# A change to a kernel

A Trainium2 kernel in raw Bass. Each change is traced through the code before it is run; then its result is given, and at the end why.

## The inputs

From the reference program:

~~~python
kernel_name = 'mk_perceiver_d2_seqx_r4_2e2080'
~~~

The reference program's inputs, by name, type and shape:

~~~text
x: float32 [1, 256, 512]
ctx_2048: float32 [1, 4096, 512]
L0_xattn_Wq: float32 [512, 512]
L0_xattn_Wk: float32 [512, 512]
L0_xattn_Wv: float32 [512, 512]
L0_attn_Wq: float32 [512, 512]
L0_attn_bq: float32 [512]
L0_attn_Bq: float32 [16, 512]
L0_attn_Aq: float32 [512, 16]
L0_attn_Wk: float32 [512, 512]
L0_attn_bk: float32 [512]
L0_attn_Bk: float32 [16, 512]
L0_attn_Ak: float32 [512, 16]
L0_attn_Wv: float32 [512, 512]
L0_attn_bv: float32 [512]
L0_attn_Bv: float32 [16, 512]
L0_attn_Av: float32 [512, 16]
L0_attn_Wo: float32 [512, 512]
L0_attn_bo: float32 [512]
L0_attn_Bo: float32 [16, 512]
L0_attn_Ao: float32 [512, 16]
L0_ffn_gate_w: float32 [16, 512]
L0_ffn_w_gate: float32 [16, 512, 352]
L0_ffn_w_up: float32 [16, 512, 352]
L0_ffn_w_down: float32 [16, 352, 512]
L0_ffn_ws_gate: float32 [512, 704]
L0_ffn_ws_up: float32 [512, 704]
L0_ffn_ws_down: float32 [704, 512]
L1_xattn_wq: float32 [512, 512]
L1_xattn_bq: float32 [512]
L1_xattn_wkv: float32 [1024, 512]
L1_xattn_bkv: float32 [1024]
L1_xattn_wp: float32 [512, 512]
L1_xattn_bp: float32 [512]
L1_attn_wq: float32 [512, 512]
L1_attn_wk: float32 [512, 128]
L1_attn_wv: float32 [512, 128]
L1_attn_wo: float32 [512, 512]
L1_ffn_wg: float32 [32, 512]
L1_ffn_w1: float32 [32, 512, 192]
L1_ffn_v1: float32 [32, 512, 192]
L1_ffn_w2: float32 [32, 192, 512]
~~~

## The kernel

This version passes the check below. Parts that the changes do not touch are left out, as marked.

~~~python
from contextlib import ExitStack
import concourse.bass as bass
import numpy as np
from concourse import mybir
F32 = mybir.dt.float32
F32R = mybir.dt.float32r
F16 = mybir.dt.float16
BF16 = mybir.dt.bfloat16
I32 = mybir.dt.int32
ALU = mybir.AluOpType
ACT = mybir.ActivationFunctionType
AX = mybir.AxisListType.X
P = 128
D = 512
NC = D // P
L = 256
NT = L // P
# ... lines 18 to 23 left out
def stage_setup(nc, ctx, A):
# ... lines 25 to 27 left out
    g.xnT = ctx.enter_context(nc.sbuf_tensor("x_norm_T", [P, NC, L], F32))
    g.ident = ctx.enter_context(nc.sbuf_tensor("ident", [P, P], F32))
    g.ident16 = ctx.enter_context(nc.sbuf_tensor("ident16", [P, P], F16))
    g.ones = ctx.enter_context(nc.sbuf_tensor("ones", [P, P], F32))
    g.zeros = ctx.enter_context(nc.sbuf_tensor("zeros", [P, 512], BF16))
# ... lines 33 to 37 left out
    g.psum = ctx.enter_context(nc.psum_tensor("psum", [P, 8, 512], F32))
    g.bank = [g.psum[:, i, :] for i in range(8)]
    g.norms = g.turns = 0
    g.x_added, g.step, g.rstd_ready, g.normed, g.turned, g.x1_w_turned, g.x1_w_copied = (
        ctx.enter_context(nc.semaphore("norm_" + n)) for n in ("x_added", "step", "rstd_ready", "normed", "turned",
# ... lines 43 to 167 left out
def stage_cross0(nc, g, A):
    with ExitStack() as ctx:
        def sb(name, shape, dt):
            return ctx.enter_context(nc.sbuf_tensor("x0_" + name, shape, dt))
        def sem(name):
            return ctx.enter_context(nc.semaphore("x0_" + name))
        HH, HP, HG = XH // 2, XH // 4, XH // 8
        HW = HH * XHD
        STEPS = 2 * MT
        SLOTS = 4
# ... lines 178 to 189 left out
        def load_half(sp, half):
            cols = slice(half * D, (half + 1) * D)
            for c in range(NC):
                sp.dma_start(w_raw[:, c, cols], A["x0_wkvT"][:, c, cols]).then_inc(w_loaded[half][c], 16)
# ... lines 194 to 216 left out
        probs = [sb("probs", [P, HG, 4 * L], F32), w_raw]
# ... lines 218 to 237 left out
        acc, s_bank, kv_bank, spare_bank = g.bank[0:2], g.bank[2:6], g.bank[6], g.bank[7]
# ... lines 239 to 250 left out
        with nc.Block() as block:
            @block.sync
            def _(sp):
                def turn(n, s, at):
                    sp.wait_ge(k_stacked, n + 1)
                    if at >= 2:
                        sp.wait_ge(scores_ready, 4 * n - 4)
# ... lines 258 to 273 left out
                def load_early(k):
                    for n in (2 * k, 2 * k + 1):
                        dst, src = ((g.x1_wq, "x1_wq"), (g.x1_wp, "x1_wp"))[n // NC]
                        sp.dma_start(dst[:, n % NC, :], A[src][:, n % NC, :]).then_inc(early_loaded[n], 16)
# ... lines 278 to 289 left out
            def _(pe):
# ... lines 291 to 306 left out
                def score(n, s, half, grp):
                    pe.wait_ge(probs_ready, 4 * n + grp + 1)
                    for b in range(2):
                        for a in range(2):
                            rows = slice(64 * a, 64 * a + 64)
                            last = pe.matmul(s_bank[2 * (grp % 2) + a][:, b * L:(b + 1) * L],
                                             keysT[rows, s % 2, 2 * grp + b, :],
                                             q_rows[rows, half * HP + 2 * grp + b, :], start=True, stop=True)
                    last.then_inc(scores_ready, 1)
                def weigh(n, s, grp):
                    pe.wait_ge(probs_ready, 4 * n + grp + 1 + 2)
                    for q in range(4):
                        at = (q % 2) * 2 * L + (q // 2) * L
                        last = pe.matmul(acc[grp // 2][32 * q:32 * q + XHD + 1, (grp % 2) * L:(grp % 2 + 1) * L],
                                         vals[:, s % 2, 4 * grp + q, :], probs[s % 2][:, grp, at:at + L],
                                         start=False, stop=False, skip_group_check=True)
                    last.then_inc(pv_done, 1)
# ... lines 324 to 349 left out
                def body(n, s, at):
                    half = half_of(at)
# ... lines 352 to 376 left out
            def _(act):
                def round_w(half, c):
                    act.wait_ge(w_loaded[half][c], 16)
                    cols = slice(half * D, (half + 1) * D)
                    act.activation(w_hi[:, c, cols], w_raw[:, c, cols], ACT.Copy).then_inc(w_rounded, 1)
                def take_keys(n, s, src):
                    act.wait_ge(k_projected, n + 1)
                    act.activation(sq[:, s % 2, :], src, ACT.Square).then_inc(k_squared, 1)
                    act.activation(k_raw[:, s, :], src, ACT.Copy).then_inc(k_copied, 1)
                def take_values(n, s, src):
                    act.wait_ge(v_projected, n + 1)
                    act.activation(vals[:, s % 2, :, 0:XHD], heads_of(src, XHD), ACT.Copy).then_inc(vals_ready, 1)
                act.sem_inc(probs_ready, 2)
# ... lines 390 to 400 left out
                for b in (0, 2):
                    act.wait_ge(q_turned, b + 1)
                    act.activation(q_rows[:, 4 * b:4 * b + 4, :].rearrange("p a n -> p (a n)"),
                                   (acc + s_bank[2:4])[b].bitcast(F16), ACT.Copy).then_inc(q_placed, 1)
                act.wait_ge(k_step, 1)
                take_keys(2, 2, k_part)
                def body(n, s, at):
                    def exps(grp):
                        act.wait_ge(scores_ready, 4 * n + grp + 1)
                        if at:
                            act.wait_ge(pv_done, 4 * n + grp - 3)
                        act.activation(probs[s % 2][:, grp, :],
                                       g.psum[:, 2 + 2 * (grp % 2):4 + 2 * (grp % 2), :].rearrange("p b n -> p (b n)"),
                                       ACT.Exp).then_inc(probs_ready, 1)
# ... lines 415 to 418 left out
                    if at == MT:
                        act.wait_ge(pv_done, 4 * MT + HG)
# ... lines 421 to 428 left out
                    if at + 1 < STEPS:
                        act.wait_ge(pv_done, 4 * n + HG)
# ... lines 431 to 433 left out
            def _(dve):
# ... lines 435 to 440 left out
                def split_w(half, c):
                    dve.wait_ge(w_rounded, NC * half + c + 1)
# ... lines 443 to 445 left out
                def norm_two(n):
# ... lines 447 to 451 left out
                    dve.tensor_scalar(ms[:, :], ss[:, :], 1.0 / XHD, RMS_EPS, ALU.mult, ALU.add).then_inc(k_step, 1)
                    dve.wait_ge(k_step, count + 2)
                    rsqrt(dve, rs[:, :], ms[:, :], rs_tmp[:, :], k_step, count + 2)
                def stack(n, s):
# ... lines 456 to 461 left out
                    dve.tensor_tensor(now[:, :, 0, :], raw3, scale, ALU.mult).then_inc(k_scaled, 1)
                    dve.tensor_tensor(k3, raw3, scale, ALU.mult).then_inc(k_scaled, 1)
# ... lines 464 to 468 left out
                dve.sem_inc(pv_done, HG)
# ... lines 470 to 483 left out
                for t in range(NT):
                    scale = q_rs[:, t * XH:(t + 1) * XH].unsqueeze(2).to_broadcast([P, XH, XHD])
                    raw3 = heads_of(s_bank[t], XHD)
                    dve.tensor_tensor(q_stack[:, t, :, 0, :], raw3, scale, ALU.mult).then_inc(q_step, 1)
                    dve.tensor_tensor(heads_of(qn[:, t, :], XHD), raw3, scale, ALU.mult).then_inc(q_step, 1)
# ... lines 489 to 499 left out
                for b in (1, 3):
                    dve.wait_ge(q_turned, b + 1)
                    dve.tensor_copy(q_rows[:, 4 * b:4 * b + 4, :].rearrange("p a n -> p (a n)"),
                                    (acc + s_bank[2:4])[b].bitcast(F16)).then_inc(q_placed, 1)
# ... lines 504 to 513 left out
                def body(n, s, at):
# ... lines 515 to 517 left out
                    if at == MT:
                        dve.wait_ge(pv_done, 4 * MT + HG)
                        dve.tensor_copy(oT[:, 2:4, :].rearrange("p a n -> p (a n)"), acc[1]).then_inc(acc_taken, 1)
# ... lines 521 to 530 left out
        with nc.Block() as block:
            @block.scalar
            def _(act):
                for b in range(2):
                    act.activation(oT[:, 4 + 2 * b:6 + 2 * b, :].rearrange("p a n -> p (a n)"), acc[b],
                                   ACT.Copy).then_inc(oT_ready, 1)
            @block.tensor
            def _(pe):
                for i in range(2):
                    for t in range(NT):
                        for grp in range(4 * i, 4 * i + 4):
                            if i and t == 0 and grp % 2 == 0:
                                pe.wait_ge(oT_ready, grp // 2 - 1)
                            last = pe.transpose(g.bank[4 + 2 * t + i][:, (grp % 4) * P:(grp % 4 + 1) * P],
                                                oT[:, grp, t * P:(t + 1) * P], g.ident[:, :])
                        last.then_inc(oT_turned, 1)
            @block.vector
            def _(dve):
# ... lines 549 to 553 left out
                for i in range(2):
                    for t in range(NT):
                        v = heads_of(g.bank[4 + 2 * t + i][:, :], 32)
                        dve.wait_ge(rsum_ready, 2 * i + t + 1)
                        dve.tensor_tensor(heads_of(o[:, t, i * L:(i + 1) * L], XHD), v[:, :, 0:XHD],
                                          rsum[:, t, 16 * i:16 * i + 16].unsqueeze(2).to_broadcast([P, 16, XHD]),
                                          ALU.mult).then_inc(o_ready, 1)
# ... lines 561 to 563 left out
def attention_core(nc, g, tag, pairs, scale, q_of, k_of, pv_of, mask, outT):
    LAG, TAKE_LAG, S_BANKS, SLOTS = 4, 2, 4, 5
    items = pairs * NT
    with ExitStack() as ctx:
        def sb(name, shape, dt):
            return ctx.enter_context(nc.sbuf_tensor(tag + name, shape, dt))
        def sem(name):
            return ctx.enter_context(nc.semaphore(tag + name))
        masked = sb("masked", [P, SLOTS, 2, L], F32) if mask is not None else None
        probs = sb("probs", [P, SLOTS, 2, L], F32)
        probsT = sb("probsT", [P, 2, NT, 2, L], F32)
        peak = sb("peak", [P, items, 2], F32)
# ... lines 576 to 578 left out
        (scores_ready, masked_ready, peak_ready, shift_ready, exps_ready, inverse_ready, probs_a_ready, probs_b_ready, turned,
         probsT_ready, pv_done) = (sem(n) for n in ("scores_ready", "masked_ready", "peak_ready", "shift_ready",
                                                    "exps_ready", "inverse_ready", "probs_a_ready", "probs_b_ready", "turned",
                                                    "probsT_ready", "pv_done"))
        with nc.Block() as block:
            @block.tensor
            def _(pe):
                def turn(i):
# ... lines 587 to 590 left out
                    for kt in range(NT):
                        for a in range(2):
                            n = kt * 2 + a
                            last = pe.transpose(g.bank[4 + i % 2][:, n * P:(n + 1) * P],
                                                probs[:, i % SLOTS, a, kt * P:(kt + 1) * P], g.ident[:, :])
                    last.then_inc(turned, 1)
                def values(p):
                    pe.wait_ge(probsT_ready, NT * p + NT)
                    for v, a, kt, o, start in pv_of(p):
                        last = pe.matmul(o, v, probsT[:, p % 2, kt, a, :], start=start, stop=True,
                                         skip_group_check=True)
                    last.then_inc(pv_done, 1)
                for i in range(items + LAG + 1):
                    if i < items:
                        if i >= S_BANKS:
                            pe.wait_ge(exps_ready, 2 * (i - S_BANKS) + 2)
                        pe.matmul(g.bank[i % S_BANKS][:, :], q_of(i // 2, i % 2), k_of(i // 2),
                                  start=True, stop=True).then_inc(scores_ready, 1)
# ... lines 609 to 614 left out
            def _(dve):
                def scores_of(i):
                    return g.bank[i % S_BANKS][:, :].rearrange("p (a k) -> p a k", a=2)
                def hide(i):
                    dve.wait_ge(scores_ready, i + 1)
# ... lines 620 to 624 left out
                def find_peak(i):
                    if mask is None:
                        dve.wait_ge(scores_ready, i + 1)
# ... lines 628 to 631 left out
                    dve.tensor_reduce(peak[:, i, :], s, AX, ALU.max).then_inc(peak_ready, 1)
                def find_shift(i):
                    dve.wait_ge(peak_ready, i + 1)
                    dve.tensor_scalar(shift[:, i, :], peak[:, i, :], -scale, None, ALU.mult).then_inc(shift_ready, 1)
# ... lines 636 to 638 left out
                def divide(i):
                    dve.wait_ge(inverse_ready, i + 1)
                    dve.tensor_scalar(probs[:, i % SLOTS, 1, :], probs[:, i % SLOTS, 1, :],
                                      inverse[:, i, 1:2], None, ALU.mult).then_inc(probs_b_ready, 1)
# ... lines 643 to 654 left out
                dve.wait_ge(pv_done, pairs)
                dve.tensor_copy(outT[:, 0:2, :].rearrange("p c n -> p (c n)"), g.bank[6][:, :])
            @block.gpsimd
            def _(pool):
                for i in range(items):
                    pool.wait_ge(inverse_ready, i + 1)
                    pool.tensor_scalar(probs[:, i % SLOTS, 0, :], probs[:, i % SLOTS, 0, :],
                                       inverse[:, i, 0:1], None, ALU.mult).then_inc(probs_a_ready, 1)
            @block.scalar
            def _(act):
                def exps(i):
# ... lines 666 to 668 left out
                    for a in range(2):
                        s = (masked[:, i % SLOTS, a, :] if mask is not None
                             else g.bank[i % S_BANKS][:, a * L:(a + 1) * L])
                        act.activation(probs[:, i % SLOTS, a, :], s, ACT.Exp, bias=shift[:, i, a:a + 1],
                                       scale=scale, accum_out=total[:, i, a:a + 1]).then_inc(exps_ready, 1)
                def take(i):
                    p, t = i // 2, i % 2
                    act.wait_ge(turned, i + 1)
                    if p >= 2:
                        act.wait_ge(pv_done, p - 1)
# ... lines 679 to 686 left out
                act.wait_ge(pv_done, pairs)
                act.activation(outT[:, 2:4, :].rearrange("p c n -> p (c n)"), g.bank[7][:, :], ACT.Copy)
A_H, A_HD, RANK, LORA = 16, 32, 16, 0.5
def stage_attn0(nc, g, A):
    with ExitStack() as ctx:
        def sb(name, shape, dt):
            return ctx.enter_context(nc.sbuf_tensor("a0_" + name, shape, dt))
        def sem(name):
            return ctx.enter_context(nc.semaphore("a0_" + name))
# ... lines 696 to 707 left out
        down_loaded, up_loaded, low_made, low_cleared, pad_cleared, q_done, k_done, v_done, lowo_made = (
            sem(n) for n in ("down_loaded", "up_loaded", "low_made", "low_cleared", "pad_cleared", "q_done",
                             "k_done", "v_done", "lowo_made"))
# ... lines 711 to 726 left out
        with ExitStack() as c1:
# ... lines 728 to 730 left out
            with nc.Block() as block:
# ... lines 732 to 753 left out
                def _(pe):
# ... lines 755 to 757 left out
                    for c in range(NC):
                        last = pe.matmul(g.bank[0][0:3 * 32, 0:L], down[:, c, 0:3, :].rearrange("p n r -> p (n r)"),
                                         g.xnT[:, c, :], start=(c == 0), stop=(c == NC - 1))
# ... lines 761 to 763 left out
                    for m in range(NC):
                        o = g.bank[6 + m // 2][:, (m % 2) * L:(m % 2 + 1) * L]
                        for c in range(NC):
                            pe.matmul(o, w[1][:, c, m * P:(m + 1) * P], g.xnT[:, c, :], start=(c == 0), stop=False,
                                      skip_group_check=True)
                        if m == 0:
                            pe.wait_ge(lowo_made, 3)
                        last = pe.matmul(o, up[low_rows(1), m * P:(m + 1) * P], low[low_rows(1), :], start=False,
                                         stop=True, skip_group_check=True)
                    last.then_inc(k_done, 1)
                    pe.wait_ge(x_split, 1)
                    for m in range(NC):
                        o = g.bank[4 + m // 2][:, (m % 2) * L:(m % 2 + 1) * L]
                        pe.matmul(o, up[low_rows(0), m * P:(m + 1) * P], low[low_rows(0), :], start=True, stop=False,
                                  skip_group_check=True)
# ... lines 779 to 784 left out
                    for t in range(NT):
# ... lines 786 to 790 left out
                        last = pe.matmul(g.bank[2 + t][:, :], low[low_rows(2), t * P:(t + 1) * P], up[low_rows(2), :],
                                         start=False, stop=True, skip_group_check=True)
                    last.then_inc(v_done, 1)
                @block.vector
                def _(dve):
# ... lines 796 to 802 left out
                    for n in range(3):
                        rows = slice(32 * n, 32 * n + RANK)
                        dve.tensor_scalar(low[rows, :], g.bank[0][rows, 0:L], LORA, None,
                                          ALU.mult).then_inc(lowo_made, 1)
                    dve.wait_ge(x_rounded, 1)
                    dve.tensor_tensor(x_lo[:, :, :], g.xnT[:, :, :], x_hi[:, :, :].bitcast(F32),
# ... lines 809 to 829 left out
                def _(act):
# ... lines 831 to 834 left out
                    act.activation(x_hi[:, :, :], g.xnT[:, :, :], ACT.Copy).then_inc(x_rounded, 1)
# ... lines 836 to 844 left out
                    act.wait_ge(v_done, 1)
# ... lines 846 to 857 left out
        low2, low2_made, out_done = sem("low2"), sem("low2_made"), sem("out_done")
        with nc.Block() as block:
            @block.tensor
            def _(pe):
                for c in range(NC):
                    last = pe.matmul(g.bank[0][0:RANK, 0:L], down[:, c, 3, 0:RANK], outT[:, c, :],
                                     start=(c == 0), stop=(c == NC - 1))
                last.then_inc(low2, 1)
                pe.wait_ge(w_loaded[3], 16)
                for t in range(NT):
                    for c in range(NC):
                        pe.matmul(g.bank[2 + t][:, :], outT[:, c, t * P:(t + 1) * P], w[3][:, c, :],
                                  start=(c == 0), stop=False)
                    pe.wait_ge(up_o_loaded, 16)
                    pe.wait_ge(low2_made, 1)
                    pe.matmul(g.bank[2 + t][:, :], low[low_rows(0), t * P:(t + 1) * P], up_o[:, :],
                              start=False, stop=True).then_inc(out_done, 1)
            @block.vector
            def _(dve):
                dve.wait_ge(low2, 1)
                dve.tensor_scalar(low[0:RANK, :], g.bank[0][0:RANK, 0:L], LORA, None,
                                  ALU.mult).then_inc(low2_made, 1)
                for t in range(NT):
                    dve.wait_ge(out_done, t + 1)
                    residual(dve, g, t, g.bank[2 + t][:, :])
B_H, B_HD, B_KV = 32, 16, 8
def stage_attn1(nc, g, A):
    with ExitStack() as ctx:
        def sb(name, shape, dt):
# ... lines 887 to 893 stand in the diff
        wv = sb("wv", [P, NC, B_KV * B_HD], F32)
        wo = sb("wo", [P, NC, D], F32)
        kT = sb("kT", [P, L], F32)
        q_pad = sb("q_pad", [P, B_KV, L], F32)
        k_pad = sb("k_pad", [P, B_KV, L], F32)
        v_pad = sb("v_pad", [P, NT, B_KV, 2 * B_HD], F32)
        ones_pad = sb("ones_pad", [P, 2, 2 * B_HD], F32)
        mask = sb("mask", [P, 2, P], F32)
# ... lines 902 to 919 stand in the diff
            sp.dma_start(wk[:, :, :], A["a1_wk"]).then_inc(wk_loaded, 16)
            sp.dma_start(wq[:, :, :], A["a1_wq"]).then_inc(wq_loaded, 16)
            sp.dma_start(wv[:, :, :], A["a1_wv"]).then_inc(wv_loaded, 16)
        stage_layernorm(nc, g, "ln_a1_", prefetch)
        with nc.Block() as block:
            @block.sync
            def _(sp):
                sp.wait_ge(k_cleared, 1)
                sp.wait_ge(k_taken, 1)
                sp.dma_start(keys_dram, kT[:, :]).then_inc(k_stored, 16)
                sp.wait_ge(k_stored, 16)
                for j in range(J):
                    sp.dma_start(k_pad[32 * j:32 * j + B_HD, :, :],
                                 keys_dram.rearrange("(n d) k -> d n k", d=B_HD)).then_inc(k_placed, 16)
                sp.wait_ge(q_taken, 2)
                for j in range(J):
                    sp.dma_start(q_pad[32 * j:32 * j + B_HD, 1::2, :],
# ... lines 937 to 946 stand in the diff
                pool.memset(mask[:, :, :], 0.0).then_inc(mask_cleared, 1)
                pool.tensor_copy(ident16[:, :], g.ident[:, :])
                pool.wait_ge(mask_cleared, 1)
                pool.affine_select(out=mask[:, 0, :], in_=mask[:, 0, :], compare_op=ALU.is_ge, fill=-1e10,
                                   base=0, pattern=[[1, P]], channel_multiplier=-1).then_inc(mask_cut, 1)
                pool.affine_select(out=mask[:, 1, :], in_=mask[:, 1, :], compare_op=ALU.is_ge, fill=-1e10,
                                   base=0, pattern=[[-1, P]], channel_multiplier=1).then_inc(mask_cut, 1)
                pool.wait_ge(mask_cut, 2)
                pool.tensor_copy(mask16[:, :, 0, :], mask[:, :, :])
                pool.tensor_copy(mask16[:, :, 1, :], mask[:, :, :]).then_inc(mask_made, 1)
                pool.memset(v_pad[:, :, :, :], 0.0)
                pool.memset(ones_pad[:, :, :], 0.0).then_inc(v_cleared, 1)
                pool.wait_ge(v_cleared, 1)
                for a in range(2):
                    last = pool.memset(ones_pad[:, a, a * B_HD:(a + 1) * B_HD], 1.0)
                last.then_inc(v_cleared, 1)
            @block.tensor
            def _(pe):
                def tops(i):
                    n = ORDER[i]
                    if i >= 2:
                        pe.wait_ge(tops_read, i - 1)
                    banks = g.bank[4 * (i % 2):4 * (i % 2) + 4]
                    for t in range(NT):
                        for j in range(J):
                            pe.matmul(banks[j][:, t * L:t * L + L - t * P],
                                      q_pad[32 * j:32 * j + B_HD, n, t * P:(t + 1) * P],
                                      k_pad[32 * j:32 * j + B_HD, n, t * P:L], start=(t == 0), stop=False,
                                      skip_group_check=True)
                    for j in range(J):
# ... lines 977 to 985 stand in the diff
                            wide = P * (kt + 1)
                            pe.matmul(g.bank[j][:, at:at + wide], k_pad[rows, n, kt * P:(kt + 1) * P],
                                      q_pad[rows, n, 0:wide], start=(kt == 1), stop=False, skip_group_check=True)
                    for j in range(J):
                        last = pe.matmul(g.bank[j][:, P:SEEN], ident16[:, :],
# ... lines 991 to 998 stand in the diff
                            wide = P * (kt + 1)
# ... lines 1000 to 1006 stand in the diff
                    pe.wait_ge(divided, c + 1)
                    for t in range(NT):
                        last = pe.matmul(g.bank[t][:, :], outT[:, c, t * P:(t + 1) * P], wo[:, c, :],
                                         start=(c == 0), stop=(c == NC - 1))
                        if c == NC - 1:
                            last.then_inc(out_done, 1)
                pe.wait_ge(wk_loaded, 16)
                for c in range(NC):
                    last = pe.matmul(g.bank[0][:, 0:L], wk[:, c, :], g.xnT[:, c, :], start=(c == 0),
                                     stop=(c == NC - 1))
                last.then_inc(k_done, 1)
                pe.wait_ge(wq_loaded, 16)
                for m in range(NC):
                    for c in range(NC):
                        last = pe.matmul(g.bank[6 + m // 2][:, (m % 2) * L:(m % 2 + 1) * L],
                                         wq[:, c, m * P:(m + 1) * P], g.xnT[:, c, :], start=(c == 0),
# ... lines 1023 to 1056 stand in the diff
            @block.vector
# ... lines 1058 to 1076 stand in the diff
                                      ALU.mult).then_inc(divided, 1)
                for t in range(NT):
                    dve.wait_ge(out_done, t + 1)
                    residual(dve, g, t, g.bank[t][:, :])
            @block.scalar
            def _(act):
                for b in range(2):
                    act.wait_ge(q_done, b + 1)
                    act.activation(q_pad[:, 4 * b:4 * b + 4:2, :], g.bank[6 + b].rearrange("p (m q) -> p m q", m=2),
                                   ACT.Copy, scale=B_HD ** -0.5).then_inc(q_taken, 1)
# ... lines 1087 to 1093 stand in the diff
                for n in range(B_KV):
                    act.wait_ge(scores_ready, n + 1)
                    if n >= 2:
                        act.wait_ge(pv_done, n - 1)
                    act.activation(probs[:, n % 2, :, :], g.psum[:, 0:4, 0:SEEN], ACT.Exp).then_inc(probs_ready, 1)
Y_H, Y_HD = 16, 32
Y_PAIRS = Y_H // 2
QMAX = 127.0
GRID_STEPS = (1, 3, 4, 5, 6)
def grid_step(dve, step, tiles, whole, grid, per_grid, done, count):
    def col(a, i):
        return a[:, i:i + 1]
    T = range(len(tiles))
    if step:
        dve.wait_ge(done, count + GRID_STEPS[step - 1] * len(tiles))
    if step == 0:
        for i in T:
            dve.tensor_reduce(col(grid, i), tiles[i], AX, ALU.max, apply_absolute_value=True).then_inc(done, 1)
    elif step == 1:
        dve.tensor_scalar(grid, grid, 1.0 / QMAX, 1e-8, ALU.mult, ALU.max).then_inc(done, len(tiles))
        dve.wait_ge(done, count + 2 * len(tiles))
        dve.reciprocal(per_grid, grid).then_inc(done, len(tiles))
    elif step == 2:
        for i in T:
            dve.tensor_scalar(tiles[i], tiles[i], col(per_grid, i), ROUND, ALU.mult, ALU.add).then_inc(done, 1)
    elif step == 3:
        for i in T:
# ... lines 1121 to 1124 left out
def stage_cross1(nc, g, A):
    with ExitStack() as ctx:
        def sb(name, shape, dt, c=ctx):
            return c.enter_context(nc.sbuf_tensor("x1_" + name, shape, dt))
        def sem(name):
            return ctx.enter_context(nc.semaphore("x1_" + name))
# ... lines 1131 to 1143 left out
        with ExitStack() as c2:
# ... lines 1145 to 1150 left out
            def turn_weights(pe):
                for i, w in enumerate((g.x1_wq, g.x1_wp)):
                    for c in range(NC):
                        if i:
                            pe.wait_ge(g.x1_w_copied, c + 1)
                        for m in range(NC):
                            last = pe.transpose(g.bank[4 + c][:, m * P:(m + 1) * P],
                                                w[:, m, c * P:(c + 1) * P], g.ident[:, :])
# ... lines 1159 to 1166 left out
            x_spread = g.xnT[:, 0, :].rearrange("p (t n) -> p t n", n=P)
            x_row = g.xnT[:, 1, :]
            x16 = g.xnT[:, 2:4, :].rearrange("p a n -> p (a n)").bitcast(F16).rearrange("p (t n) -> p t n", n=D)
# ... lines 1170 to 1183 left out
            ctx_hi_ready, ctx_split, unit_done, unit_taken, keys_hi_ready, scores_ready, scores_read = (
                sem(n) for n in ("ctx_hi_ready", "ctx_split", "unit_done", "unit_taken", "keys_hi_ready",
                                 "scores_ready", "scores_read"))
# ... lines 1187 to 1197 left out
            with nc.Block() as block:
                @block.sync
                def _(sp):
# ... lines 1201 to 1215 left out
                    for rows, src in enumerate((qT_hi, qT_hi, qT_lo)):
                        for j in range(4):
                            sp.dma_start(q_stack[32 * rows:32 * rows + 32, j::4, :].bitcast(F32),
                                         src[32 * j:32 * j + 32, :, :].bitcast(F32)).then_inc(stack_stored, 16)
# ... lines 1220 to 1246 left out
                def _(pe):
# ... lines 1248 to 1266 left out
                    def score(k, u, i, banks, read):
                        m, t = i // NT, i % NT
                        pe.wait_ge(scores_read, NC * NT * k + read + 1)
                        for j in range(BANKS):
                            rows = slice(32 * j, 32 * j + 32)
                            last = pe.matmul(banks[j], qT_hi[rows, m, t * P:(t + 1) * P], keys_hi[rows, u, m, :],
                                             start=True, stop=True)
                        last.then_inc(scores_ready, 1)
                    def query():
                        pe.wait_ge(x_spread_ready, NT)
                        for t in range(NT):
                            last = pe.transpose(g.bank[3][:, t * P:(t + 1) * P], x_spread[:, t, :], g.ident[:, :])
# ... lines 1279 to 1302 left out
                    def body(k, u, prep):
                        for i in range(NC * NT):
# ... lines 1305 to 1311 left out
                            if prep or i <= UNITS:
                                score(k, u, i, g.bank[0:4], i)
                            else:
                                if i == UNITS + 1:
                                    pe.wait_ge(unit_taken, 2 * UNITS * CHUNKS + UNITS)
                                score(k, u, i, g.bank[4 * (i % 2):4 * (i % 2) + 4], i - 1)
                    turns(pe, body)
                @block.scalar
                def _(act):
# ... lines 1321 to 1341 left out
                    for t in range(NT):
                        act.activation(x_spread[:, t, :], g.zeros[:, 0:P], ACT.Identity,
# ... lines 1344 to 1365 left out
                def _(dve):
# ... lines 1367 to 1372 left out
                    def body(k, u, prep):
                        for i in range(NC * NT):
# ... lines 1375 to 1379 left out
                            dve.wait_ge(scores_ready, NC * NT * k + i + 1)
                            at = 0 if prep or i <= UNITS else BANKS * (i % 2)
                            dve.tensor_reduce(peaks[:, t, 4 * m:4 * m + 4, bass.ds(k, 1)].rearrange("p h k -> p (h k)"),
                                              g.psum[:, at:at + BANKS, :], AX, ALU.max).then_inc(scores_read, 1)
                    def query():
# ... lines 1385 to 1393 left out
                        for m in range(NC):
                            dve.scalar_tensor_tensor(out=qT[:, m, :],
                                                     in0=g.bank[2 + m // 2][:, (m % 2) * L:(m % 2 + 1) * L],
                                                     scalar=g.x1_grid[:, 0, m:m + 1], in1=x_row[:, :], op0=ALU.mult,
                                                     op1=ALU.mult).then_inc(q_ready, 1)
                        dve.wait_ge(q_ready, NC)
                        for m in range(NC):
                            dve.tensor_scalar(qT[:, m, :], qT[:, m, :], bias[:, 0, m:m + 1], Y_HD ** -0.5, ALU.add,
                                              ALU.mult).then_inc(q_ready, 1)
# ... lines 1403 to 1418 left out
        def load_keys(sp, n, s, cs=slice(0, NC), loaded=None):
# ... lines 1420 to 1424 left out
        with ExitStack() as c3:
            peak = sb("peak", [P, NT, Y_H], F32, c3)
            warm = sb("warm", [P, 1], F32, c3)
            peakT = sb("peakT", [Y_H, L], F32, c3)
            peak_found, peak_turned, peak_taken, peak_placed = (
                sem(n) for n in ("peak_found", "peak_turned", "peak_taken", "peak_placed"))
            with nc.Block() as block:
                @block.vector
                def _(dve):
                    dve.tensor_reduce(peak[:, :, :], peaks[:, :, :, :], AX, ALU.max).then_inc(peak_found, 1)
                    dve.wait_ge(peak_turned, 1)
                    dve.tensor_scalar(peakT[:, :], g.bank[0][0:Y_H, 0:L], -1.0, None, ALU.mult).then_inc(peak_taken, 1)
# ... lines 1437 to 1440 left out
                def _(pe):
                    pe.wait_ge(peak_found, 1)
                    for t in range(NT):
                        last = pe.transpose(g.bank[0][0:Y_H, t * P:(t + 1) * P], peak[:, t, :], g.ident[:, :])
                    last.then_inc(peak_turned, 1)
                    for b in g.bank[4:8]:
                        pe.matmul(b[:, :], g.zeros[:, 0:P], g.zeros[:, :], start=True, stop=False,
                                  skip_group_check=True)
# ... lines 1449 to 1452 left out
                def _(act):
# ... lines 1454 to 1456 left out
                    act.activation(warm[:, :], g.zeros[:, 0:1], ACT.Exp)
                @block.sync
                def _(sp):
                    load_keys(sp, 0, 0, slice(0, NC // 2), k_first)
                    sp.wait_ge(peak_taken, 1)
                    sp.dma_start(q_stack[3 * Y_HD:3 * Y_HD + 1, :, :].bitcast(F32), peakT[:, :].bitcast(F32)).then_inc(peak_placed, 16)
                    load_keys(sp, 0, 0, slice(NC // 2, NC))
                    sp.wait_ge(peak_placed, 16)
        with ExitStack() as c4:
            RING, LAG, BANKS = Y_PAIRS, 4, 4
            probs = sb("probs", [P, Y_PAIRS, 2 * L], F32, c4)
            s_ready, probs_ready, pv_done, added = (
                sem(n) for n in ("s_ready", "probs_ready", "pv_done", "added"))
# ... lines 1470 to 1477 left out
            with nc.Block() as block:
# ... lines 1479 to 1490 left out
                def _(dve):
                    def body(T, v, first, prep):
                        for p in range(0, Y_PAIRS, 2):
# ... lines 1494 to 1496 left out
                            dve.wait_ge(probs_ready, 8 * T + p + 2 + BANKS)
                            if first:
                                dve.tensor_copy(sums[:, two, :], probs[:, two, :]).then_inc(added, 2)
# ... lines 1500 to 1502 left out
                            dve.tensor_tensor(sums[:, two, :], sums[:, two, :], probs[:, two, :],
# ... lines 1504 to 1507 left out
                def _(act):
                    def body(T, v, first, prep):
                        for p in range(0, Y_PAIRS, 2):
                            n = 8 * T + p
                            act.wait_ge(s_ready, n + 2)
                            act.wait_ge(pv_done, n + 2)
                            if p not in pe_sums(v - 1):
                                act.wait_ge(added, added_with(T - 1, v - 1, p))
                            act.activation(probs[:, p:p + 2, :], g.psum[:, p % BANKS:p % BANKS + 2, :],
                                           ACT.Exp).then_inc(probs_ready, 2)
                    act.sem_inc(probs_ready, BANKS)
                    turns(act, body)
                @block.tensor
                def _(pe):
                    def add_up(p, src):
                        for a in range(2):
                            h = 2 * p + a
                            grp, q = h // 4, h % 4
                            last = pe.matmul(g.bank[6 + grp // 2][32 * q:32 * q + 32, (grp % 2) * L:(grp % 2 + 1) * L],
                                             g.ones[:, 0:32], src[:, p, a * L:(a + 1) * L], start=False, stop=False,
                                             skip_group_check=True)
                        return last
                    def values(T, v, p):
# ... lines 1531 to 1538 left out
                        last.then_inc(pv_done, 1)
                    def body(T, v, first, prep):
# ... lines 1541 to 1543 left out
                        for p in range(0, Y_PAIRS, LAG):
# ... lines 1545 to 1547 left out
                            for b in range(LAG):
                                pe.wait_ge(probs_ready, n + b + 1)
# ... lines 1550 to 1555 left out
                            if p >= LAG or not first:
                                pe.wait_ge(probs_ready, n + BANKS)
# ... lines 1558 to 1562 left out
                    pe.sem_inc(pv_done, RING)
                    for T in range(MT):
                        body(T, T % 4, T == 0, T < MT - 1)
                    pe.wait_ge(probs_ready, 8 * MT + BANKS)
# ... lines 1567 to 1571 left out
        with ExitStack() as c5:
# ... lines 1573 to 1579 left out
            (out_taken, sum_taken, turned, inverted, divided, biased, step_done, o_turned, o_taken, projected, scaled, wp_spread_ready,
             wp_row_turned, wp_row_taken) = (
                 sem("f_" + n) for n in ("out_taken", "sum_taken", "turned", "inverted", "divided", "biased", "step_done", "o_turned", "o_taken",
# ... lines 1583 to 1587 left out
            with nc.Block() as block:
# ... lines 1589 to 1632 left out
                def _(dve):
# ... lines 1634 to 1636 left out
                    for t in range(NT):
                        dve.wait_ge(turned, t + 1)
                        dve.reciprocal(inv[:, t, :], by_head(g.bank[3 + t][:, :])[:, :, 0]).then_inc(inverted, 1)
                        dve.wait_ge(inverted, t + 1)
                        dve.tensor_tensor(by_head(o[:, t, :]), by_head(g.bank[t][:, :]),
                                          inv[:, t, :].unsqueeze(2).to_broadcast([P, Y_H, Y_HD]),
                                          ALU.mult).then_inc(divided, 1)
                        dve.wait_ge(divided, t + 1)
# ... lines 1645 to 1650 left out
                    for t in range(NT):
                        dve.wait_ge(projected, t + 1)
                        dve.scalar_tensor_tensor(out=y[:, t, :], in0=g.bank[6 + t][:, :], scalar=grid[:, t:t + 1],
                                                 in1=wp_row[:, :], op0=ALU.mult, op1=ALU.mult).then_inc(scaled, 1)
                        dve.wait_ge(scaled, t + 1)
                        residual(dve, g, t, y[:, t, :])
def stage_moe0(nc, g, A):
    tag, E, BEST, TOTAL = "m0_", 16, 2, 18
    PAIRS, PARTS, PAD, REST = TOTAL // 2, 3, 8 - BEST, P // 2
    WIDTH, GU_AT = (4 * P, 4 * P, 3 * P), (0, NC * 4 * P, NC * 8 * P)
    DN_LOADS, WEIGHT_LOADS = (16, 16, 32), (16, 16, 48)
    with ExitStack() as ctx:
        def sb(name, shape, dt):
            return ctx.enter_context(nc.sbuf_tensor(tag + name, shape, dt))
        def sem(name):
            return ctx.enter_context(nc.semaphore(tag + name))
# ... lines 1667 to 1732 left out
        with nc.Block() as block:
# ... lines 1734 to 1819 left out
            def _(dve):
# ... lines 1821 to 1857 left out
                def weigh(k, n, p):
                    w = weight[:, 2:4, :] if p == 2 else weight[:, p:p + 1, :].to_broadcast([P, 2, L])
                    dve.wait_ge(h_ready, 2 * n + 2)
                    dve.wait_ge(weight_loaded[p], WEIGHT_LOADS[p] * (k + 1))
                    dve.tensor_tensor(h[p][:, :, :], h[p][:, :, :], w, ALU.mult).then_inc(scaled, 1)
# ... lines 1863 to 1953 left out
def stage_moe1(nc, g, A):
    tag, E, BEST, H = "m1_", 32, 8, 192
    PAIRS, FC, REST = E // 2, 3, H - P
    with ExitStack() as ctx:
        def sb(name, shape, dt):
            return ctx.enter_context(nc.sbuf_tensor(tag + name, shape, dt))
        def sem(name):
            return ctx.enter_context(nc.semaphore(tag + name))
# ... lines 1962 to 2020 left out
        with nc.Block() as block:
# ... lines 2022 to 2052 left out
            def _(act):
# ... lines 2054 to 2059 left out
                def activate(k, j):
                    for f in range(2):
                        count = 4 * k + 2 * j + f + 1
                        src = gu_bank[2 * j][:, 0:L] if f == 0 else gu_bank[2 * j + 1][gate_rows[j], 0:L]
# ... lines 2064 to 2098 left out
            def _(dve):
# ... lines 2100 to 2138 left out
                def weigh(k, u):
                    dve.wait_ge(h_ready, 4 * k + 8)
                    dve.wait_ge(weight_loaded[u], 64 * (k // 2 + 1) if isinstance(k, int) else 32 * k + 64 - 32 * u)
                    dve.tensor_tensor(hw[:, :, :], h[:, :, :],
                                      weight[:, u, :, :], ALU.mult).then_inc(scaled, 1)
# ... lines 2144 to 2234 left out
def lay_out(inputs):
# ... lines 2236 to 2243 left out
    wk, wv = kv[0::2], kv[1::2]
# ... lines 2245 to 2304 left out
~~~

## The check

Each version is built for the chip and then run in the instruction-level simulator with its race detector on. The run must end, and the outputs must be finite and agree with the reference within bounds. A version can fail by a data race, a semaphore race, a deadlock, NaN or inf, wrong values, a read of memory that it has not written, or a refusal by the build. The simulator fills memory that was never written with NaN and refuses most reads of bytes that still belong to an earlier tile.

## Change 1, to the kernel above

~~~diff
--- before.py
+++ after.py
@@ -887,7 +887,7 @@
             return ctx.enter_context(nc.sbuf_tensor("a1_" + name, shape, dt))
         def sem(name):
             return ctx.enter_context(nc.semaphore("a1_" + name))
-        J, PAIRS, SEEN = B_H // B_KV, B_KV // 2, L + P
+        J, PAIRS, SEEN, HALF = B_H // B_KV, B_KV // 2, L + P, B_KV // 2
         keys_dram = nc.dram_tensor("a1_keys_dram", (B_KV * B_HD, L), F32, kind="Internal").ap()
         wq = sb("wq", [P, NC, D], F32)
         wk = sb("wk", [P, NC, B_KV * B_HD], F32)
@@ -902,18 +902,18 @@
         mask16 = sb("mask16", [P, 2, 2, P], BF16)
         ident16 = sb("ident_bf16", [P, P], BF16)
         peak = sb("peak", [P, NT, B_H], F32)
-        peakT = sb("peakT", [B_H, L], F32)
+        peakT = sb("peakT", [B_H // 2, 2, L], F32)
         probs = sb("probs", [P, 2, J, SEEN], F32)
         inverse = sb("inverse", [P, 2, L], F32)
         outT = sb("outT", [P, PAIRS, L], F32)
         (wq_loaded, wk_loaded, wv_loaded, wo_loaded, k_cleared, mask_cleared, mask_cut, mask_made, v_cleared,
          k_done, k_taken, k_stored, k_placed, q_done, q_taken, q_placed, v_done, v_taken, tops_ready, tops_read, peak_turned,
-         peak_taken, peak_placed, scores_ready, probs_ready, pv_done, inverted, divided, out_done) = (
+         peak_taken,  scores_ready, probs_ready, pv_done, inverted, divided, out_done) = (
              sem(n) for n in (
                  "wq_loaded", "wk_loaded", "wv_loaded", "wo_loaded", "k_cleared", "mask_cleared", "mask_cut",
                  "mask_made", "v_cleared", "k_done", "k_taken", "k_stored", "k_placed", "q_done", "q_taken", "q_placed",
-                 "v_done", "v_taken", "tops_ready", "tops_read", "peak_turned", "peak_taken", "peak_placed",
-                 "scores_ready", "probs_ready", "pv_done", "inverted", "divided", "out_done"))
+                 "v_done", "v_taken", "tops_ready", "tops_read", "peak_turned", "peak_taken", "scores_ready", "probs_ready", "pv_done", "inverted", "divided", "out_done"))
+        peak_placed = [sem("peak_placed%d" % half) for half in range(2)]
         ORDER = list(range(0, B_KV, 2)) + list(range(1, B_KV, 2))
         acc = g.bank[4:8]
         def prefetch(sp):
@@ -937,10 +937,11 @@
                                  q_pad[32 * j + B_HD:32 * j + 2 * B_HD, 0::2, :]).then_inc(q_placed, 16)
                 sp.dma_start(wo[:, :, :], A["a1_wo"]).then_inc(wo_loaded, 16)
                 sp.wait_ge(q_placed, 16 * J)
-                sp.wait_ge(peak_taken, 1)
-                for j in range(J):
-                    sp.dma_start(q_pad[32 * j + B_HD:32 * j + B_HD + 1, :, :],
-                                 peakT[B_KV * j:B_KV * j + B_KV, :]).then_inc(peak_placed, 16)
+                for s in range(2):
+                    sp.wait_ge(peak_taken, s + 1)
+                    for j in range(J):
+                        sp.dma_start(q_pad[32 * j + B_HD:32 * j + B_HD + 1, s::2, :],
+                                     peakT[HALF * j:HALF * j + HALF, s, :]).then_inc(peak_placed[s], 16)
             @block.gpsimd
             def _(pool):
                 pool.memset(k_pad[:, :, :], 1.0).then_inc(k_cleared, 1)
@@ -977,9 +978,15 @@
                         last = pe.matmul(banks[j].rearrange("p (t k) -> p t k", t=NT)[:, :, 0:P], ident16[:, :],
                                          mask16[:, 0, :, :], start=False, stop=True, skip_group_check=True)
                     last.then_inc(tops_ready, 1)
-                def score(n):
-                    if n:
-                        pe.wait_ge(probs_ready, n)
+                def turn_peaks(half, b):
+                    for t in range(NT):
+                        last = pe.transpose(g.bank[b + t][0:J * HALF, SEEN:SEEN + P],
+                                            peak[:, t, J * HALF * half:J * HALF * (half + 1)], g.ident[:, :])
+                    last.then_inc(peak_turned, 1)
+                def score(i):
+                    n = ORDER[i]
+                    if i:
+                        pe.wait_ge(probs_ready, i)
                     for kt, at in ((1, 0), (0, L)):
                         for j in range(J):
                             rows = slice(32 * j, 32 * j + B_HD + 1)
@@ -991,8 +998,9 @@
                                          mask16[:, 1, :, :].rearrange("p a k -> p (a k)"), start=False, stop=True,
                                          skip_group_check=True)
                     last.then_inc(scores_ready, 1)
-                def weigh(n):
-                    pe.wait_ge(probs_ready, n + 1)
+                def weigh(i):
+                    pe.wait_ge(probs_ready, i + 1)
+                    n = ORDER[i]
                     p, a = n // 2, n % 2
                     for at_out, w in ((0, None), (L, ones_pad[:, a, :])):
                         for kt, at in ((1, 0), (0, L)):
@@ -1000,7 +1008,7 @@
                             for j in range(J):
                                 last = pe.matmul(acc[p][32 * j:32 * j + 32, at_out:at_out + wide],
                                                  v_pad[:, kt, n, :] if w is None else w,
-                                                 probs[:, n % 2, j, at:at + wide], start=False, stop=False,
+                                                 probs[:, i % 2, j, at:at + wide], start=False, stop=False,
                                                  skip_group_check=True)
                     last.then_inc(pv_done, 1)
                 def project(c):
@@ -1023,34 +1031,41 @@
                                          stop=(c == NC - 1))
                     if m % 2:
                         last.then_inc(q_done, 1)
+                pe.wait_ge(wv_loaded, 16)
+                for t in range(NT):
+                    for c in range(NC):
+                        last = pe.matmul(g.bank[4 + t][:, 0:P], g.xnT[:, c, t * P:(t + 1) * P], wv[:, c, :],
+                                         start=(c == 0), stop=(c == NC - 1))
+                last.then_inc(v_done, 1)
                 pe.wait_ge(mask_made, 1)
                 pe.wait_ge(k_placed, 16 * J)
                 for i in range(B_KV):
                     if i < 2:
                         pe.wait_ge(q_taken, i + 1)
-                    if i == B_KV // 2:
+                    if i == 1:
+                        pe.wait_ge(v_taken, 1)
+                    if i == HALF:
                         pe.wait_ge(q_placed, 16 * J)
+                    if i == HALF + 1:
+                        pe.wait_ge(tops_read, HALF)
+                        turn_peaks(0, 6)
+                        pe.wait_ge(peak_taken, 1)
                     tops(i)
+                pe.wait_ge(tops_read, B_KV - 1)
+                pe.wait_ge(peak_placed[0], 16 * J)
+                score(0)
                 pe.wait_ge(tops_read, B_KV)
-                for t in range(NT):
-                    last = pe.transpose(g.bank[2][0:B_H, t * P:(t + 1) * P], peak[:, t, :], g.ident[:, :])
-                last.then_inc(peak_turned, 1)
-                pe.wait_ge(wv_loaded, 16)
-                for t in range(NT):
-                    for c in range(NC):
-                        last = pe.matmul(g.bank[t][:, 0:P], g.xnT[:, c, t * P:(t + 1) * P], wv[:, c, :],
-                                         start=(c == 0), stop=(c == NC - 1))
-                last.then_inc(v_done, 1)
-                for b in acc:
-                    pe.matmul(b, g.zeros[:, 0:P], g.zeros[:, :], start=True, stop=False, skip_group_check=True)
-                pe.wait_ge(v_cleared, 2)
-                pe.wait_ge(v_taken, 1)
-                pe.wait_ge(peak_placed, 16 * J)
-                score(0)
-                for n in range(B_KV):
-                    if n + 1 < B_KV:
-                        score(n + 1)
-                    weigh(n)
+                turn_peaks(1, 6)
+                for p in range(PAIRS):
+                    if p == 2:
+                        pe.wait_ge(peak_taken, 2)
+                    pe.matmul(acc[p], g.zeros[:, 0:P], g.zeros[:, :], start=True, stop=False, skip_group_check=True)
+                for i in range(B_KV):
+                    if i + 1 == HALF:
+                        pe.wait_ge(peak_placed[1], 16 * J)
+                    if i + 1 < B_KV:
+                        score(i + 1)
+                    weigh(i)
                 pe.wait_ge(wo_loaded, 16)
                 for c in range(PAIRS):
                     project(c)
@@ -1058,19 +1073,25 @@
             def _(dve):
                 dve.wait_ge(k_done, 1)
                 dve.tensor_copy(kT[:, :], g.bank[0][:, 0:L]).then_inc(k_taken, 1)
+                def take_peaks(half, b):
+                    dve.wait_ge(peak_turned, half + 1)
+                    dve.tensor_scalar(peakT[:, half, :].rearrange("p (t q) -> p t q", t=NT),
+                                      g.psum[0:J * HALF, b:b + NT, SEEN:SEEN + P], -1.0, None,
+                                      ALU.mult).then_inc(peak_taken, 1)
                 for i in range(B_KV):
                     n, at = ORDER[i], 4 * (i % 2)
+                    if i == HALF:
+                        take_peaks(0, 6)
                     dve.wait_ge(tops_ready, i + 1)
                     for t in range(NT):
                         last = dve.tensor_reduce(
-                            peak[:, t, :].rearrange("p (j n) -> p j n", n=B_KV)[:, :, n:n + 1]
+                            peak[:, t, :].rearrange("p (s j m) -> p s j m", s=2, m=HALF)[:, n % 2, :, n // 2:n // 2 + 1]
                             .rearrange("p j n -> p (j n)"),
                             g.psum[:, at:at + 4, t * L:t * L + L - t * P], AX, ALU.max)
                     last.then_inc(tops_read, 1)
-                dve.wait_ge(peak_turned, 1)
-                dve.tensor_scalar(peakT[:, :], g.bank[2][0:B_H, 0:L], -1.0, None, ALU.mult).then_inc(peak_taken, 1)
+                take_peaks(1, 6)
                 for p in range(PAIRS):
-                    dve.wait_ge(pv_done, 2 * p + 2)
+                    dve.wait_ge(pv_done, HALF + p + 1)
                     dve.reciprocal(inverse[:, p % 2, :], acc[p][:, L:2 * L]).then_inc(inverted, 1)
                     dve.wait_ge(inverted, p + 1)
                     dve.tensor_tensor(outT[:, p, :], acc[p][:, 0:L], inverse[:, p % 2, :],
@@ -1087,7 +1108,7 @@
                 act.wait_ge(v_cleared, 2)
                 act.wait_ge(v_done, 1)
                 for t in range(NT):
-                    src = g.bank[t][:, 0:P].rearrange("p (n d) -> p n d", d=B_HD)
+                    src = g.bank[4 + t][:, 0:P].rearrange("p (n d) -> p n d", d=B_HD)
                     for a in range(2):
                         last = act.activation(v_pad[:, t, a::2, a * B_HD:(a + 1) * B_HD], src[:, a::2, :], ACT.Copy)
                 last.then_inc(v_taken, 1)
~~~

### Trace

1. The diff in order.
   - Names: `HALF` = 4; `peakT` becomes [16, 2, 256]; `peak_placed` becomes two semaphores.
   - Sync: peak DMAs split by parity `s`, into `q_pad[32j+16, s::2, :]`.
   - PE: new `turn_peaks` (banks b, b+1, columns 384:512); `score` and `weigh` take position i through `ORDER`; `probs` slot i % 2; V projection moved ahead of `tops` into banks 4, 5; waits rearranged, `v_cleared` wait dropped.
   - DVE: `take_peaks`; `peak` layout (s j m); `pv_done` wait is HALF+p+1.
   - ACT: values read from banks 4, 5.

2. Names and counts. `peak_placed` leaves both the target tuple and the string list, so they still match. The list `peak_placed` is made afterwards under names `peak_placed0` and `peak_placed1`, a net gain of one semaphore. `peakT` goes from 1 KiB to 2 KiB per partition, a small growth.

3. Peak layout. `ORDER` is 0,2,4,6,1,3,5,7. For head n the reduce writes index 16·(n%2) + 4j + n//2. Trip i=0 (n=0) writes 0,4,8,12; i=3 (n=6) writes 3,7,11,15; i=7 (n=7) writes 19,23,27,31. So after four trips columns 0:16 are complete. `turn_peaks(half)` transposes columns 16·half to 16·half+16, giving rows 4j+m. The DMA sends `peakT[4j:4j+4, s, :]` to heads s, s+2, s+4, s+6, which is n = s+2m. The indices agree. Shapes are [1,4,256] and [4,256]; the unchanged `q_stack[3 * Y_HD:3 * Y_HD + 1, :, :]` copy has the same kind of pair, [1,16,256] from [16,256], so a leading size of one is accepted. The step of 2 is along the free dimension, and the partition stays in dim 0.

4. Does the V projection collide in banks 4, 5? K uses bank 0 and Q banks 6, 7. `tops(0)` uses banks 0–3. `tops(1)` is the first to write banks 4–7, and at i == 1 PE waits `q_taken` 2 and `v_taken` 1. ACT increments `v_taken` after reading both banks. Could that wait hang? ACT takes Q twice, then waits `v_cleared` 2 (Pool, with no dependence on PE) and `v_done` 1, which PE issues before `tops`. Pool's chain waits only on its own semaphores. No cycle.

5. The removed PE wait on `v_cleared` guarded `ones_pad`, read in `weigh`. ACT waits `v_cleared` 2 before the activation that increments `v_taken`, and PE waits `v_taken` at i == 1. The order is carried through ACT.

6. `turn_peaks(0, 6)` at i = 5. PE first waits `tops_read` 4: DVE has finished i=3, the last reader of banks 4–7, and all even peaks are in place. `tops(4)`, issued before, is in banks 0–3. The transposes write banks 6, 7, and `peak_turned` becomes 1. DVE at i = 4 sits in `take_peaks(0, 6)`, which needs exactly that; its earlier increments already give PE its 4. Then `peak_taken` 1 releases PE to `tops(5)`, which overwrites banks 4–7. So neither a hang nor a bank conflict. DVE's reduce for i=4 comes after `take_peaks` and writes columns 16 upward, disjoint from the transposes' input.

7. Does the transpose read or leave anything bad? It writes 16 partitions × 128 fp32 columns per bank; `g.psum[0:16, 6:8, 384:512]` reads exactly those as [16,2,128], matching the output view. `tops` uses columns 0:256 and 256:384 only. The Trainium skill's PSUM page says `first_mm` clears written bits over the whole bank and touched quadrants; nothing accumulates in banks 6, 7 at that moment, and `tops(5)` opens with `start=(t == 0)`, so the bits are reset there. `tops` gives columns 128:256 no `stop=True`, but all its matmuls carry `skip_group_check=True`, and the removed transposes likewise wrote bank 2 after `tops(6)` had left the same columns so, without `skip_group_check`, and were accepted there.

8. `score(0)` starts after `tops_read` 7. Trip i=6 used banks 0–3 and has been read; DVE at i=7 reads banks 4–7. `score(0)` writes only 0–3. Its row 32j+16 of even heads needs `peak_placed[0]` 64, four DMAs of 16 each, with no other DMA on that semaphore. The Trainium skill's DMA page warns about partial completions filling another's count; the full total of all four is waited, so nothing can be short.

9. Are the even peaks written too early? ACT wrote all partitions of even heads; upper halves are the source for odd heads. Sync waits `q_placed` 64 before the peak loop, so that source has been read. Meanwhile `tops(5..7)` reads rows 32j to 32j+16 exclusive and odd heads; the DMA touches only row 32j+16 of even heads. The s=1 DMA lands in odd heads while `score(0..2)` reads even ones. Disjoint bytes.

10. `turn_peaks(1, 6)`: after `tops_read` 8, banks 6, 7 are free and columns 16:32 are complete. Zero matmuls go to banks 4, 5 at once; at p == 2 PE waits `peak_taken` 2, so DVE has left banks 6, 7 before they are zeroed. `take_peaks(1, 6)` waits `peak_turned` 2, the second increment only.

11. The main loop. i=0: `score(1)` waits `probs_ready` 1, then `weigh(0)`. i=3: `peak_placed[1]` 64 is waited, then `score(4)` for head 1. Sync reaches those DMAs after `peak_taken` 2, which needs nothing later from PE. i=7: only `weigh(7)`. ACT writes `probs` slot n % 2 by position, after `pv_done` n−1, and `weigh` reads i % 2, so the slots match. `start=(kt == 1)` on columns 0:256 clears the bank, and columns 256:384 then overwrite.

12. The tail. Pairs finish at positions 4, 5, 6, 7 (heads 1, 3, 5, 7), so pair p needs `pv_done` 5+p, which is HALF+p+1. While DVE reads bank 4, PE's `weigh(5)` writes bank 5, then 6, 7. `project` writes banks 0, 1 after all `weigh` calls, hence after `probs_ready` 8, and ACT no longer reads them.

13. Weighing. No count, bank or index fails to close. The riskiest access is the transposes into banks 6, 7 in the midst of `tops`; `pe.wait_ge(tops_read, HALF)` before and `pe.wait_ge(peak_taken, 1)` after bound it. The strided one-partition DMA destination carries a small remaining risk at the build. The forecast is a pass.

Verdict before the run: it passes the check (chance of passing: 91 in 100).

### Result

The version passed the check.

## Why change 1 passed

A near version failed with a data race:

~~~text
PsumBankConflict: PSUM bank conflict (core 0): DVE READ(psum) and the earlier PE WRITE(psum) both use PSUM bank 6, partitions 0-31, and nothing orders them: the earlier instruction is PE instruction #8077 and engine DVE is only synchronized with PE instructions through #8066.
Prior Instruction I-9230 :  PE Matmult out=[dt.float32@psum_set+3072:[[4096, 128], [256, 2], [1, 128]]] in=[dt.bfloat16@a1_mask16_set:[[512, 128], [1, 256]], dt.bfloat16@a1_ident_bf16_set:[[128, 128], [1, 128]]] start_tensor_calc=False stop_tensor_calc=True tile_size=(128, 128) tile_position=(0, 0) 
[cut]
~~~

From that version to this one:

~~~diff
--- before.py
+++ after.py
@@ -1050,4 +1050,5 @@
                         pe.wait_ge(tops_read, HALF)
                         turn_peaks(0, 6)
+                        pe.wait_ge(peak_taken, 1)
                     tops(i)
                 pe.wait_ge(tops_read, B_KV - 1)
@@ -1055,7 +1056,9 @@
                 score(0)
                 pe.wait_ge(tops_read, B_KV)
-                for b in acc:
-                    pe.matmul(b, g.zeros[:, 0:P], g.zeros[:, :], start=True, stop=False, skip_group_check=True)
-                turn_peaks(1, 2)
+                turn_peaks(1, 6)
+                for p in range(PAIRS):
+                    if p == 2:
+                        pe.wait_ge(peak_taken, 2)
+                    pe.matmul(acc[p], g.zeros[:, 0:P], g.zeros[:, :], start=True, stop=False, skip_group_check=True)
                 for i in range(B_KV):
                     if i + 1 == HALF:
@@ -1078,5 +1081,5 @@
                 for i in range(B_KV):
                     n, at = ORDER[i], 4 * (i % 2)
-                    if i == HALF + 1:
+                    if i == HALF:
                         take_peaks(0, 6)
                     dve.wait_ge(tops_ready, i + 1)
@@ -1087,5 +1090,5 @@
                             g.psum[:, at:at + 4, t * L:t * L + L - t * P], AX, ALU.max)
                     last.then_inc(tops_read, 1)
-                take_peaks(1, 2)
+                take_peaks(1, 6)
                 for p in range(PAIRS):
                     dve.wait_ge(pv_done, HALF + p + 1)
~~~

Most exposed are banks 6 and 7 in the middle of the `tops` loop. `turn_peaks(0, 6)` parks the peaks there, DVE reads them, and `tops(5)` fills banks 4 to 7 next. `pe.wait_ge(peak_taken, 1)` holds `tops(5)` until DVE's read is done.

The near version lacked that line and called `take_peaks(0, 6)` at `i == HALF + 1`. DVE had waited for the transposes only, while PE ran on. The PE instruction reported, with output at 3072 = 6·512 and shape `[256, 2], [1, 128]`, is the mask matmul of `tops` for bank 6. If #8066 is the last transpose, #8077 is the eleventh matmul of `tops(5)`: eight score matmuls, then the third mask. The DVE instruction is not named; it is likely the read in `take_peaks(0, 6)`.

The columns differ (384:512 against 0:128 and 256:384), so the rule is about the bank. The message states it, and the skill's PSUM page agrees: two engines must not use one bank × quadrant at once.

Moving the call to `i == HALF` alone would not order the pair. The near version's `turn_peaks(1, 2)` also wrote banks 2 and 3 while ACT could read `score(0)` there; that clash is not run. Here it uses 6, and `pe.wait_ge(peak_taken, 2)` guards the zeroing.

On a chip. No chip run of this version is shown, and a pass in the simulator leaves that open.

The trace in hindsight. The forecast was right. Step 6 decided it: it bounds the borrowed banks 6 and 7 by `tops_read` 4 before and `peak_taken` 1 after. Step 10 does the same for the second half.

Step 9 is false in its range: "while `score(0..2)` reads even ones". `score(3)` is issued at loop trip 2, before the `peak_placed[1]` wait at trip 3, so positions 1 to 3 can run beside that DMA. `score(0)` cannot: it precedes `turn_peaks(1, 6)` on PE, and the DMA waits `peak_taken` 2. Positions 1 to 3 are heads 2, 4, 6, so the bytes stay disjoint.

The result settles, for the builder and the simulator, the one-partition strided DMA destination of step 3 and the transposes of step 7 into banks 6 and 7, after matmuls of `tops` that all carry `skip_group_check=True`.

To carry over. When a change borrows unused columns of a PSUM bank between two uses of that bank, check that the next writer on PE waits for the other engine's read to finish; disjoint columns of one bank × quadrant do not separate two engines.
